# A change to a kernel

A Trainium2 kernel in raw Bass. Each change is traced through the code before it is run; then its result is given, and at the end why.

## The inputs

The reference program's inputs, by name, type and shape:

~~~text
x: float32 [16, 1024, 64]
adj: int32 [1024, 1024]
L0_gnn_W: float32 [64, 64]
L0_gnn_a: float32 [128, 1]
L1_gnn_w0: float32 [1, 1]
L1_gnn_b0: float32 [1]
L1_gnn_wa: float32 [64]
L1_gnn_ba: float32 [64]
L2_gnn_W: float32 [64, 64]
L2_gnn_a: float32 [128, 1]
L3_gnn_Wh: float32 [4, 64, 64]
L3_gnn_bh: float32 [4, 64]
L3_gnn_Wo: float32 [64, 256]
L3_gnn_bo: float32 [64]
L3_gnn_gamma: float32 [64]
L3_gnn_beta: float32 [64]
~~~

## The kernel

This version passes the check below. Parts that the changes do not touch are left out, as marked.

~~~python
from contextlib import ExitStack
import concourse.bass as bass
from concourse import mybir
F32 = mybir.dt.float32
F32R = mybir.dt.float32r
I32 = mybir.dt.int32
ALU = mybir.AluOpType
ACT = mybir.ActivationFunctionType
AX = mybir.AxisListType
BATCH, NODES, DIM = 16, 1024, 64
P = 128
TILES = NODES // P
# ... lines 13 to 16 left out
HEADS = 4
# ... lines 18 to 24 left out
def wait(engine, semaphore, count):
    if not isinstance(count, int) or count > 0:
        engine.wait_ge(semaphore, count)
def over_nodes(column):
    return column.unsqueeze(2).to_broadcast([P, TILES, DIM])
def over_tiles(row):
    return row.unsqueeze(1).to_broadcast([P, TILES, DIM])
def x_rows(ins):
    return ins["x"].rearrange("b (t p) d -> p b t d", p=P)
class Memory:
    def __init__(self, nc, stack, stage):
        self.nc, self.stack, self.stage = nc, stack, stage
        self.semaphores = []
        stack.callback(self.release_semaphores)
    def sbuf(self, name, shape, dtype=F32):
        return self.stack.enter_context(self.nc.sbuf_tensor(f"{self.stage}_{name}", shape, dtype))
    def psum(self, name, shape=(P, NODES), dtype=F32):
        return self.stack.enter_context(self.nc.psum_tensor(f"{self.stage}_{name}", list(shape), dtype))
    def semaphore(self, name):
        self.semaphores.append(self.nc.alloc_semaphore(f"{self.stage}_{name}"))
        return self.semaphores[-1]
# ... lines 46 to 49 left out
class LayerNorm:
    def __init__(self, mem, name, exponent):
        self.exponent = exponent
        self.y = mem.sbuf(f"{name}_y", [P, TILES, DIM])
        self.centred = mem.sbuf(f"{name}_centred", [P, TILES, DIM])
        self.squares = mem.sbuf(f"{name}_squares", [P, TILES, DIM])
        self.sums = mem.sbuf(f"{name}_sums", [P, TILES])
        self.minus_mean = mem.sbuf(f"{name}_minus_mean", [P, TILES])
        self.sum_squares = mem.sbuf(f"{name}_sum_squares", [P, TILES])
        self.variances = mem.sbuf(f"{name}_variances", [P, TILES])
        self.rstd = mem.sbuf(f"{name}_rstd", [P, TILES])
        self.y_ready = mem.semaphore(f"{name}_y_ready")
        self.sums_ready = mem.semaphore(f"{name}_sums_ready")
        self.mean_ready = mem.semaphore(f"{name}_mean_ready")
        self.centred_ready = mem.semaphore(f"{name}_centred_ready")
        self.squares_ready = mem.semaphore(f"{name}_squares_ready")
        self.sum_squares_ready = mem.semaphore(f"{name}_sum_squares_ready")
        self.variance_ready = mem.semaphore(f"{name}_variance_ready")
        self.rstd_ready = mem.semaphore(f"{name}_rstd_ready")
# ... lines 69 to 92 left out
class NodeNorm:
    def __init__(self, mem, name, exponent):
        self.exponent = exponent
        self.y = [mem.sbuf(f"{name}_y{k}", [P, TILES, DIM]) for k in range(2)]
        self.squares = mem.sbuf(f"{name}_squares", [P, TILES, DIM])
        self.sums = mem.sbuf(f"{name}_sums", [P, TILES])
        self.minus_mean = mem.sbuf(f"{name}_minus_mean", [P, TILES])
        self.sum_squares = mem.sbuf(f"{name}_sum_squares", [P, TILES])
        self.variances = mem.sbuf(f"{name}_variances", [P, TILES])
        self.rstd = mem.sbuf(f"{name}_rstd", [P, TILES])
        self.offset = mem.sbuf(f"{name}_offset", [P, TILES])
        self.y_ready = mem.semaphore(f"{name}_y_ready")
        self.sums_ready = mem.semaphore(f"{name}_sums_ready")
        self.mean_ready = mem.semaphore(f"{name}_mean_ready")
        self.sum_squares_ready = mem.semaphore(f"{name}_sum_squares_ready")
        self.variance_ready = mem.semaphore(f"{name}_variance_ready")
        self.rstd_ready = mem.semaphore(f"{name}_rstd_ready")
        self.offset_ready = mem.semaphore(f"{name}_offset_ready")
# ... lines 111 to 138 left out
def setup(nc, ins, keep):
    with ExitStack() as stack:
        mem = Memory(nc, stack, "setup")
        adj = mem.sbuf("adj", [P, TILES, NODES], I32)
        rows = mem.sbuf("rows", [P, TILES, NODES])
        ones = mem.sbuf("ones", [P, P], F32R)
        row_used = mem.sbuf("row_used", [P, 1])
        degree = mem.psum("degree")
        turned = [mem.psum(f"turned{k}") for k in range(2)]
        loaded = [mem.semaphore(f"loaded{t}") for t in range(TILES)]
        consts, masked, turned_full, copied, degree_ready, empty_ready = (
            mem.semaphore(n) for n in ("consts", "masked", "turned_full", "copied", "degree_ready", "empty_ready"))
        adj_v = ins["adj"].rearrange("(t p) j -> p t j", p=P)
        with nc.Block() as block:
            @block.sync
            def _(sp):
# ... lines 155 to 160 stand in the diff
                pool.memset(keep.minus_half[:, :], -0.5).then_inc(consts, 1)
                pool.memset(ones[:, :].bitcast(F32), 1.0).then_inc(consts, 1)
# ... lines 163 to 168 stand in the diff
                pool.wait_ge(consts, 8)
                pool.affine_select(out=keep.ident[:, :], in_=keep.ident[:, :], compare_op=ALU.not_equal, fill=1.0,
                                   base=0, pattern=[[-1, P]], channel_multiplier=1).then_inc(consts, 1)
            @block.vector
            def _(dve):
                for t in range(TILES):
                    dve.wait_ge(loaded[t], 16)
                    dve.tensor_scalar(rows[:, t, :], adj[:, t, :], 0.0, None, ALU.is_gt).then_inc(masked, 1)
                dve.wait_ge(consts, 9)
                dve.wait_ge(degree_ready, 1)
                dve.tensor_scalar(keep.empty[:, :], degree[:, :], 0.0, row_used[:, 0:1], ALU.is_equal, ALU.mult)\
                   .then_inc(empty_ready, 1)
            @block.tensor
            def _(pe):
                pe.wait_ge(consts, 9)
                for i in range(TILES):
                    pe.wait_ge(masked, i + 1)
                    if i >= 2:
                        pe.wait_ge(copied, i - 1)
                    for j in range(TILES):
                        last = pe.transpose(turned[i % 2][:, j * P:(j + 1) * P], rows[:, i, j * P:(j + 1) * P],
                                            keep.ident[:, :])
                    last.then_inc(turned_full, 1)
                pe.wait_ge(copied, TILES)
                for j in range(TILES):
                    for h in range(HALVES):
                        last = pe.matmul(degree[:, h * HALF:(h + 1) * HALF], ones[:, :],
                                         keep.mask[:, j, h * HALF:(h + 1) * HALF],
                                         start=(j == 0), stop=(j == TILES - 1))
                last.then_inc(degree_ready, 1)
            @block.scalar
            def _(act):
                for i in range(TILES):
                    act.wait_ge(turned_full, i + 1)
# ... lines 203 to 217 stand in the diff
        x_turned = sb("x_turned", [P, HALF])
        hidden = sb("hidden", [P, TILES, AUG])
        tile_top = sb("tile_top", [P, 1])
        top_pair = sb("top_pair", [1, 2])
        tops = sb("tops", [P, 2])
        below = sb("below", [P, TILES])
        gain = [sb(f"gain{k}", [P, TILES]) for k in range(2)]
        above = sb("above", [P, NODES])
# ... lines 226 to 232 left out
        expd = sb("expd", [P, TILES, DIM])
        elu = sb("elu", [P, TILES, DIM])
        norm = NodeNorm(mem, "norm", keep.minus_half)
        ps_x = mem.psum("ps_x")
        ps_row = [mem.psum(f"ps_row{k}") for k in range(2)]
        ps_out = mem.psum("ps_out")
        free = HALF + PAIRS * AUG
        turned_cols = slice(free, free + P)
# ... lines 241 to 248 stand in the diff
            sem(n) for n in ("turned_top_full", "minus_top_ready", "pair_ready", "tops_full", "top_ready",
                             "below_ready", "gain_ready", "low_ready",
                             "above_ready", "row_ready"))
        values_ready, total_full, mean_row_ready = (sem(n) for n in ("values_ready", "total_full", "mean_row_ready"))
        weights_ready, weights_used = sem("weights_ready"), sem("weights_used")
        recip_ready, mixed_ready, negated_ready, expd_ready, elu_ready, x_written = (
            sem(n) for n in ("recip_ready", "mixed_ready", "negated_ready", "expd_ready", "elu_ready", "x_written"))
        def slot_cols(k, h):
            at = h * HALF + k * AUG
            return slice(at, at + AUG)
        def rows(h):
            return slice(h * DIM, (h + 1) * DIM)
        def by_tile(psum, a, b):
            return psum[:, :].rearrange("p (t c) -> p t c", c=WIDE)[:, :, a:b]
# ... lines 263 to 272 stand in the diff
            def _(pool):
                for s in range(2):
                    pool.memset(values[s][:, :, AUG:WIDE], 0.0).then_inc(empty_tile, 1)
                    pool.memset(mean_row[s][:, :], 0.0).then_inc(empty_tile, 1)
                pool.wait_ge(empty_tile, 4)
                for s in range(2):
                    pool.memset(mean_row[s][0:1, DIM:AUG], 1.0).then_inc(empty_tile, 1)
                def scale_values(b, s):
                    pool.wait_ge(low_ready, b + 1)
                    wait(pool, weights_used, TILES * (b - 1))
                    pool.tensor_tensor(values[s][:, :, 0:DIM], hidden[:, :, 0:DIM],
                                       values[s][:, :, DIM:AUG].to_broadcast([P, TILES, DIM]), ALU.mult)\
                        .then_inc(values_ready, 1)
                def residual(b):
                    wait(pool, x_written, TILES * (b - 1))
                    pool.wait_ge(elu_ready, b + 1)
                    pool.tensor_tensor(norm.y[(b + 1) % 2][:, :, :], elu[:, :, :], keep.x[:, b, :, :], ALU.add)\
                        .then_inc(norm.y_ready, 1)
                scale_values(0, 0)
                for b in range(BATCH):
                    if b > 1:
                        norm.inverse_deviation(pool, b - 1)
                    if b:
                        residual(b - 1)
                    if b + 1 < BATCH:
                        scale_values(b + 1, (b + 1) % 2)
                norm.inverse_deviation(pool, BATCH - 1)
                residual(BATCH - 1)
                norm.inverse_deviation(pool, BATCH)
            @block.vector
            def _(dve):
                dve.wait_ge(loaded, 64)
                dve.tensor_copy(a_wide[:, 0:1], a_cols[:, 1:2]).then_inc(w_ready, 1)
                dve.tensor_copy(a_wide[:, 1:1 + P], a_cols[:, 0:1].to_broadcast([DIM, P])).then_inc(w_ready, 1)
                dve.wait_ge(w_full, 1)
                for half in range(2):
                    dve.tensor_copy(w_turned[:, half, :], ps_x[0:DIM, 0:DIM]).then_inc(w_ready, 1)
                dve.tensor_copy(w_aug[:, 0:DIM], w[:, :]).then_inc(w_ready, 1)
                dve.wait_ge(prod_full, 1)
                dve.tensor_copy(w_aug[:, DIM:AUG], ps_row[0][:, 0:1]).then_inc(prod_ready, 1)
                dve.tensor_copy(w_wide[:, :], ps_row[0][:, 1:1 + P]).then_inc(prod_ready, 1)
# ... lines 314 to 337 left out
                def divide(b):
                    dve.wait_ge(weights_used, TILES * (b + 1))
                    dve.reciprocal(recip[:, :].unsqueeze(2), by_tile(ps_out, DIM, AUG)).then_inc(recip_ready, 1)
# ... lines 341 to 388 left out
            @block.scalar
            def _(act):
# ... lines 391 to 406 left out
                def factors(b, s):
# ... lines 408 to 419 left out
                    act.activation(values[s][:, :, DIM:AUG], below[:, :].unsqueeze(2), ACT.Exp, scale=SLOPE)\
# ... lines 421 to 456 left out
            @block.tensor
            def _(pe):
                pe.wait_ge(loaded, 64)
                pe.transpose(ps_x[0:DIM, 0:DIM], w[0:DIM, :], keep.ident[0:DIM, 0:DIM]).then_inc(w_full, 1)
                pe.wait_ge(w_ready, 5)
                pe.matmul(ps_row[0][:, 0:P + 1], w_turned[:, :, :].rearrange("c k d -> c (k d)"), a_wide[:, :], start=True, stop=True)\
                  .then_inc(prod_full, 1)
                pe.wait_ge(prod_ready, 2)
# ... lines 465 to 545 left out
def dot_layer(nc, stage, keep, ins, out):
    with ExitStack() as stack:
        mem = Memory(nc, stack, stage)
        sb, sem = mem.sbuf, mem.semaphore
        RING = 4
        PAIRS = HEADS // 2
        SECOND = PAIRS
        CHUNKS = HALF // P
        CAT = HEADS * DIM
        DENS = 2 * NODES // P
        STEPS = PAIRS * TILES + TILES // 2
# ... lines 557 to 572 stand in the diff
        x_high = [sb(f"x_high{k}", [P, NODES], F32R) for k in range(2)]
        x_low = [sb(f"x_low{k}", [P, NODES], F32R) for k in range(2)]
        g_high = [sb(f"g_high{k}", [P, NODES], F32R) for k in range(PAIRS)]
        g_low = [sb(f"g_low{k}", [P, NODES], F32R) for k in range(PAIRS)]
        products = sb("products", [P, NODES], F32R)
        mixture = [sb(f"mixture{k}", [P, NODES]) for k in range(PAIRS)]
        sloped = sb("sloped", [P, NODES])
        cat = [sb(f"cat{k}", [P, NODES]) for k in range(PAIRS)]
# ... lines 581 to 592 left out
        biased = sb("biased", [P, TILES, DIM])
        inner = LayerNorm(mem, "inner", keep.minus_half)
        outer = LayerNorm(mem, "outer", keep.minus_half)
        normed = sb("normed", [P, TILES, DIM])
        gained = outer.centred
        shifted = normed
        dens_out = nc.dram_tensor("dens_out", (PAIRS * BATCH, 2, NODES), F32).ap()
        recip_out = nc.dram_tensor("recip_out", (PAIRS * BATCH, 2, NODES), F32).ap()
# ... lines 601 to 608 stand in the diff
        mixture_ready, dens_sent, dens_back, head_recip_ready, recip_sent, recip_spread = (
            sem(n) for n in ("mixture_ready", "dens_sent", "dens_back", "head_recip_ready", "recip_sent",
                             "recip_spread"))
        heads_full, heads_sloped, cat_ready, cat_scaled, h_plain_ready, values_full, h_values_ready = (
            sem(n) for n in ("heads_full", "heads_sloped", "cat_ready", "cat_scaled", "h_plain_ready", "values_full",
                             "h_values_ready"))
        h_full, h_squares_ready, h_high_ready, h_low_ready, h_high_swapped, h_low_swapped, h_norm_full, h_norm_ready = (
            sem(n) for n in ("h_full", "h_squares_ready", "h_high_ready", "h_low_ready", "h_high_swapped",
                             "h_low_swapped", "h_norm_full", "h_norm_ready"))
        scores_full, exp_ready, weights_ready, weights_used = (
            sem(n) for n in ("scores_full", "exp_ready", "weights_ready", "weights_used"))
        recip_ready, mixed_ready, biased_ready = (sem(n) for n in ("recip_ready", "mixed_ready", "biased_ready"))
        normed_ready, gained_ready, shifted_ready, x_written, stored = (
            sem(n) for n in ("normed_ready", "gained_ready", "shifted_ready", "x_written", "stored"))
# ... lines 623 to 630 left out
        class Step:
            def __init__(self, b, s, first, last, index):
                self.b, self.s, self.first, self.last = b, s, first, last
# ... lines 634 to 640 left out
        class Before(Step):
            def __init__(self, st):
# ... lines 643 to 646 left out
                else:
                    super().__init__(st.b, st.s, st.first, st.last, PAIRS * TILES + st.t - 1 if st.phase == SECOND
                                     else st.phase * TILES + st.t - 1)
        def run_batch(run, b, s, first=False, last=False):
            for index in range(PAIRS * TILES if first else STEPS):
                run(Step(b, s, first, last, index))
        def run_all(run):
            for b in range(BATCH):
                run_batch(run, b, b % 2, first=b == 0, last=b == BATCH - 1)
        final_step = first_step(BATCH)
# ... lines 657 to 672 stand in the diff
                    for h in range(HALVES):
                        sp.dma_start(h_high[rows(1 - h), cols(1)].bitcast(F32), h_high[rows(h), cols(0)].bitcast(F32))\
                          .then_inc(h_high_swapped, 16)
                    sp.wait_ge(h_low_ready, n + 1)
                    for h in range(HALVES):
                        sp.dma_start(h_low[rows(1 - h), cols(1)].bitcast(F32), h_low[rows(h), cols(0)].bitcast(F32))\
                          .then_inc(h_low_swapped, 16)
                def spread_recip(b, pair):
                    n = PAIRS * b + pair
                    sp.wait_ge(mixture_ready, HALVES * (n + 1))
                    for g in range(2):
                        sp.dma_start(dens_out[n, g:g + 1, :], mixture[pair][g * DIM:g * DIM + 1, :])\
                          .then_inc(dens_sent, 16)
                    sp.wait_ge(dens_sent, 32 * (n + 1))
                    sp.dma_start(dens[:, :], dens_out[n, :, :].rearrange("g (p k) -> (g p) k", k=DENS))\
                      .then_inc(dens_back, 16)
                    sp.wait_ge(head_recip_ready, n + 1)
                    sp.dma_start(recip_out[n, :, :].rearrange("g (p k) -> (g p) k", k=DENS), head_recip[:, :])\
                      .then_inc(recip_sent, 16)
                    sp.wait_ge(recip_sent, 16 * (n + 1))
                    wait(sp, cat_scaled, n - 1)
                    for g in range(2):
                        sp.dma_start(recip_wide[pair][rows(g), :], recip_out[n, g:g + 1, :].to_broadcast([DIM, NODES]))\
                          .then_inc(recip_spread, 16)
                def store(n):
                    sp.wait_ge(x_written, n + 1)
                    sp.dma_start(out_v[:, n, :, :], keep.x[:, n, :, :]).then_inc(stored, 16)
                for b in range(BATCH):
                    spread_recip(b, 0)
                    if b:
                        swap(b - 1)
                    if b > 1:
                        store(b - 2)
                    spread_recip(b, 1)
                swap(BATCH - 1)
                store(BATCH - 2)
                store(BATCH - 1)
# ... lines 710 to 716 stand in the diff
                pool.memset(h_values[:, :, 0:1], 1.0).then_inc(set_up, 1)
                pool.memset(ones[:, :].bitcast(F32), 1.0).then_inc(set_up, 1)
                pool.memset(minus_sum[:, :].bitcast(F32), 0.0).then_inc(set_up, 1)
                pool.wait_ge(set_up, 6)
                for h in range(HALVES):
                    pool.memset(minus_sum[rows(h), h * DIM:h * DIM + 1].bitcast(F32), -1.0).then_inc(set_up, 1)
                pool.wait_ge(loaded, 16 * LOADS)
                def stage_x(b, s, used):
                    pool.wait_ge(set_up, SET_UP)
                    wait(pool, weights_used, used)
                    pool.tensor_copy(x_stage[s][:, :, :, 1:DIM], keep.x[:, b, :, 1:DIM].unsqueeze(2)
                                     .to_broadcast([P, TILES, 2, DIM - 1])).then_inc(staged, 1)
                def add_bias(n):
                    pool.wait_ge(mixed_ready, n)
                    pool.tensor_tensor(biased[:, :, :], mixed[:, :, :], over_tiles(rows_in[:, 0, :]), ALU.add)\
                        .then_inc(biased_ready, 1)
                def inner_affine(n):
# ... lines 734 to 738 left out
                    pool.tensor_tensor(gained[:, :, :], normed[:, :, :], over_tiles(rows_in[:, 1, :]), ALU.mult)\
                        .then_inc(gained_ready, 1)
                    pool.wait_ge(gained_ready, n)
                    pool.tensor_tensor(shifted[:, :, :], gained[:, :, :], over_tiles(rows_in[:, 2, :]), ALU.add)\
                        .then_inc(shifted_ready, 1)
                    pool.wait_ge(set_up, SET_UP)
# ... lines 745 to 748 left out
                def write_x(n):
                    outer.inverse_deviation(pool, n)
                    pool.wait_ge(set_up, SET_UP)
# ... lines 752 to 754 left out
                def run(st):
# ... lines 756 to 759 left out
                    if not st.last:
                        stage_x(st.b + 1, 1 - st.s, 0 if st.first else 2 * (first_step(st.b - 1) + PAIRS * TILES))
# ... lines 762 to 765 left out
                pool.wait_ge(set_up, SET_UP)
# ... lines 767 to 777 left out
            @block.vector
            def _(dve):
                dve.wait_ge(loaded, 16 * LOADS)
                for g in range(2):
                    for copy in range(2):
                        dve.tensor_scalar(wh_twice[:, g, copy, :], wh_in[:, g, :], wh_in[:, g, 0:1], None,
                                          ALU.subtract).then_inc(twice_ready, 1)
                dve.tensor_copy(wo_twice[:, :, :, :], wo_in[:, :].rearrange("e (h d) -> e h d", h=HEADS).unsqueeze(2)
                                .to_broadcast([DIM, HEADS, 2, DIM])).then_inc(twice_ready, 1)
                for t in range(TILES):
                    dve.tensor_tensor(keep.mask[:, t, t * P:(t + 1) * P],
                                      keep.mask[:, t, t * P:(t + 1) * P].bitcast(F32), keep.ident[:, :], ALU.max)\
                       .then_inc(built, 1)
                dve.wait_ge(set_up, SET_UP)
                dve.wait_ge(prods_full, 1)
                for h in range(HEADS):
                    at = (h % 2) * HALF + (h // 2) * DIM
                    dve.tensor_copy(form_high[:, h // 2, rows(h % 2)], ps_prep[:, at:at + DIM]).then_inc(form_ready, 1)
                for h in range(HEADS):
                    at = (h % 2) * HALF + (h // 2) * DIM
                    dve.wait_ge(form_ready, h + 1)
                    dve.tensor_tensor(form_low[:, h // 2, rows(h % 2)], ps_prep[:, at:at + DIM],
                                      form_high[:, h // 2, rows(h % 2)].bitcast(F32), ALU.subtract).then_inc(built, 2)
                for h in range(HEADS):
                    at, part = P + h * DIM, rows(h % 2)
                    dve.tensor_tensor(post[part, h // 2, part], ps_prep[part, at:at + DIM], bias_rows[part, h, :],
                                      ALU.add).then_inc(built, 1)
                    dve.tensor_copy(wo_stack[part, h // 2, :], ps_out[part, rows(h)]).then_inc(built, 1)
                dve.wait_ge(built, BUILT)
# ... lines 807 to 842 left out
                def mask_heads(st, half):
                    dve.wait_ge(exp_ready, 4 * st.q + 2 * (half + 1))
                    buf = weights[st.slot + half][:, :].rearrange("p (g n) -> p g n", g=2)
                    dve.tensor_tensor(buf, buf, keep.mask[:, st.t, cols(half)].bitcast(F32).unsqueeze(1)
                                      .to_broadcast([P, 2, HALF]), ALU.mult).then_inc(weights_ready, 1)
# ... lines 848 to 852 left out
                def divide_second(n, used):
                    dve.wait_ge(weights_used, used)
                    sums = ps_out[:, :].rearrange("p (t c) -> p t c", c=WIDE)
                    dve.reciprocal(recip[:, :].unsqueeze(2), sums[:, :, 0:1]).then_inc(recip_ready, 1)
# ... lines 857 to 863 left out
                def run(st):
                    at, ended, b = st.name, st.has_ended, st.b
                    if at == ("s1" if ended else "s3") and not st.first:
# ... lines 867 to 871 left out
                    if at == "r1" and not st.first:
                        lower_h(b - 1)
                    if at == ("r1" if st.first else "r4") and not st.last:
                        lower_x(b + 1, 1 - st.s)
                    if at == ("r2" if st.first else "e1") and not st.last:
                        multiply_g(b + 1, 1 - st.s, 0)
                    if at == ("r4" if st.first else "e3") and not st.last:
                        lower_g(b + 1, 0)
                    if at == ("r7" if st.first else "r6"):
# ... lines 881 to 891 left out
                    if at == "s2" and not st.first and not ended:
                        invert_heads(b - 1, 1)
                    if at == ("s3" if ended else "s5") and not st.first:
# ... lines 895 to 933 left out
            @block.scalar
            def _(act):
# ... lines 936 to 942 left out
                def copy_mixture(b, pair, used):
                    for half in range(HALVES):
                        act.wait_ge(weights_used, used + half)
                        wait(act, heads_full, PAIRS * (b - 1) + pair + 1)
                        wait(act, dens_sent, 32 * (PAIRS * (b - 1) + pair + 1))
                        act.activation(mixture[pair][:, cols(half)], ps_out[:, cols(half)], ACT.Copy)\
# ... lines 949 to 969 left out
                def exp_heads(st):
                    for half in range(HALVES):
                        act.wait_ge(scores_full, 2 * st.q + half + 1)
                        wait(act, weights_used, st.item + half + 1 - RING)
                        act.activation(weights[st.slot + half][:, :], ps_scores[half][:, :], ACT.Exp)\
# ... lines 975 to 980 left out
                def run(st):
# ... lines 982 to 986 left out
                    if at == "s0" and not st.first and not ended:
                        copy_mixture(b - 1, 1, st.item - 1)
                    if at == ("s0" if ended else "s2") and not st.first:
# ... lines 990 to 996 left out
                    if at == "r0" and not st.first:
                        round_h(b - 1)
                    if at == "r1" and not st.first:
                        copy_h_norm(b - 1)
                    if at == "r2" and not st.first:
                        copy_h_values(b - 1, st.item - 2 * (st.phase * TILES + st.t))
                    if at == ("r0" if st.first else "r3") and not st.last:
# ... lines 1004 to 1006 left out
                    if at == ("r6" if st.first else "r5"):
# ... lines 1008 to 1010 left out
                    if at == ("r3" if st.first else "e2") and not st.last:
                        round_g(b + 1, 0)
                act.wait_ge(set_up, SET_UP)
                act.wait_ge(built, BUILT)
# ... lines 1015 to 1029 left out
            @block.tensor
            def _(pe):
                pe.wait_ge(twice_ready, 5)
                pe.wait_ge(loaded, 16 * LOADS)
                for h in range(HEADS):
# ... lines 1035 to 1041 left out
                for h in range(HEADS):
                    last = pe.transpose(ps_out[:, rows(h)], wo_twice[:, h, :, :].rearrange("e k d -> e (k d)"),
                                        keep.ident[0:DIM, 0:DIM])
                last.then_inc(prods_full, 1)
                pe.wait_ge(built, BUILT)
                pe.wait_ge(set_up, SET_UP)
# ... lines 1048 to 1072 left out
                def make_heads(b, pair):
                    pe.wait_ge(mixture_ready, HALVES * (PAIRS * b + pair + 1))
                    for half in range(HALVES):
                        last = pe.matmul(ps_prep[:, cols(half)], post[:, pair, :], mixture[pair][:, cols(half)],
# ... lines 1077 to 1095 left out
                def scores_heads(st, after_heads):
# ... lines 1097 to 1100 left out
                    for half in range(HALVES):
                        wait(pe, exp_ready, 4 * st.q - (2 if after_heads and half == 0 else 0))
                        for g in range(2):
                            pe.matmul(ps_scores[half][:, cols(g)], x_high[s][rows(g), nodes],
                                      g_high[pair][rows(g), cols(half)], start=True, stop=False)
                        for g in range(2):
                            pe.matmul(ps_scores[half][:, cols(g)], x_low[s][rows(g), nodes],
                                      g_high[pair][rows(g), cols(half)], start=False, stop=False)
                        for g in range(2):
                            last = pe.matmul(ps_scores[half][:, cols(g)], x_high[s][rows(g), nodes],
                                             g_low[pair][rows(g), cols(half)], start=False, stop=True)
# ... lines 1112 to 1136 left out
                def multiply_heads(st):
                    if st.t == 0 and st.phase == 0 and not st.first:
                        if st.has_ended:
                            pe.wait_ge(mixed_ready, st.b - 1)
                        else:
                            pe.wait_ge(mixture_ready, HEADS * st.b)
                    if st.t == 0 and st.phase == 1:
                        pe.wait_ge(mixture_ready, HEADS * st.b + 2)
                    for half in range(HALVES):
                        pe.wait_ge(weights_ready, st.item + half + 1)
                        for g in range(2):
                            last = pe.matmul(ps_out[rows(g), cols(half)], x_stage[st.s][:, st.t, g, :],
                                             weights[st.slot + half][:, cols(g)], start=(st.t == 0),
# ... lines 1150 to 1165 left out
                def multiply(st):
                    if st.phase == SECOND:
                        multiply_second(st.q, st.slot, st.b - 1, st.t,
                                        lambda: pe.wait_ge(mixture_ready, HEADS * (st.b + 1)))
                    else:
                        multiply_heads(st)
                def jobs(st):
                    at, ended, b, s = st.name, st.has_ended, st.b, st.s
                    if at == ("s0" if ended else "s2") and not st.first:
# ... lines 1175 to 1183 left out
                    if at == "r0" and not st.first:
                        pe.wait_ge(g_low_ready, PAIRS * b + 2)
                        make_h(b - 1)
                    if at == "r1" and not st.first:
                        norm_h(b - 1)
                    if at == "r2" and not st.first:
                        turn_values(b - 1)
                    if at == ("r0" if st.first else "r3") and not st.last:
                        pe.wait_ge(g_low_ready, PAIRS * b + 2)
                        if not st.first:
# ... lines 1194 to 1196 left out
                    if at == ("r2" if st.first else "e1") and not st.last:
                        if not st.first:
                            pe.wait_ge(cat_ready, PAIRS * b + 1)
                        make_g(b + 1, 1 - s, 0)
                    if at == ("r3" if st.first else "e2") and not st.last:
                        norm_g(b + 1, 0)
                    if at == ("r6" if st.first else "r5"):
                        if st.first:
# ... lines 1205 to 1211 left out
                def run(st):
                    starts_all = st.starts and st.first
# ... lines 1214 to 1235 left out
                        scores_second(final_step + p, b, p, False)
                    if p:
                        multiply_second(final_step + p - 1, (2 * p - 2) % RING, b, p - 1,
                                        lambda: pe.wait_ge(mixed_ready, b))
def feature_layer(nc, stage, keep, ins):
    with ExitStack() as stack:
        mem = Memory(nc, stack, stage)
        sb, sem = mem.sbuf, mem.semaphore
# ... lines 1244 to 1252 stand in the diff
        soft = [sb(f"soft{k}", [P, TILES, DIM]) for k in range(2)]
        feat = [sb(f"feat{k}", [P, TILES, DIM]) for k in range(2)]
        product = [sb(f"product{k}", [P, TILES, DIM]) for k in range(2)]
        tile_top = sb("tile_top", [P, DIM])
        top = sb("top", [DIM, 1])
        top_biased = sb("top_biased", [DIM, 1])
        top_square = sb("top_square", [DIM, DIM])
        shifted = sb("shifted", [P, TILES, DIM])
# ... lines 1261 to 1264 left out
        logs = sb("logs", [P, TILES, DIM])
        near = sb("near", [P, TILES, DIM])
        nearly_one = sb("nearly_one", [P, TILES, DIM])
        minus_mixed = sb("minus_mixed", [P, TILES, DIM])
        mixed = sb("mixed", [P, TILES, DIM])
        norm = LayerNorm(mem, "norm", keep.minus_half)
        ps_top = mem.psum("ps_top", (P, HALF))
        ps_wide = mem.psum("ps_wide", (P, HALF))
# ... lines 1273 to 1279 stand in the diff
            sem(n) for n in ("feat_ready", "product_ready", "tile_top_ready", "top_full", "top_ready",
                             "biased_ready", "square_ready", "wide_full"))
        shifted_ready, exp_ready, exact_ready, high_ready, rest_ready = (
            sem(n) for n in ("shifted_ready", "exp_ready", "exact_ready", "high_ready", "rest_ready"))
        total_full, count_ready, totals_ready, totals_low_ready = (
            sem(n) for n in ("total_full", "count_ready", "totals_ready", "totals_low_ready"))
        out_full, turned_ready, back_full, logs_ready, near_ready, one_ready, minus_ready, mixed_ready, x_written = (
            sem(n) for n in ("out_full", "turned_ready", "back_full", "logs_ready", "near_ready", "one_ready",
# ... lines 1288 to 1292 left out
        def values_of(h):
            return ps_back[h][:, :].rearrange("p (t c) -> p t c", c=BOTH)[:, :, 0:DIM]
        def weights_of(h):
            return ps_back[h][:, :].rearrange("p (t c) -> p t c", c=BOTH)[:, :, DIM:BOTH]
        def run_all(step):
            for k in range(-3, BATCH + 3):
                step(k)
        def has(b):
            return 0 <= b < BATCH
# ... lines 1302 to 1315 stand in the diff
                    pool.memset(totals[k][:, :].bitcast(F32), 0.0).then_inc(count_ready, 1)
                pool.wait_ge(count_ready, 2)
                for k in range(2):
                    pool.memset(totals[k][0:1, DIM:BOTH].bitcast(F32), float(NODES)).then_inc(count_ready, 1)
                pool.wait_ge(loaded, 64)
                pool.wait_ge(count_ready, 4)
                def add_feat(b, s):
                    pool.wait_ge(soft_ready, b + 1)
# ... lines 1324 to 1326 left out
                def score_nodes(b, s):
                    pool.wait_ge(feat_ready, b + 1)
                    wait(pool, shifted_ready, b - 1)
                    pool.tensor_tensor(product[s][:, :, :], feat[s][:, :, :], over_tiles(factor_row[:, :]), ALU.mult)\
# ... lines 1331 to 1361 left out
            @block.vector
            def _(dve):
                dve.wait_ge(loaded, 64)
                dve.wait_ge(count_ready, 4)
                dve.tensor_scalar(scalars[:, 2:3], scalars[:, 0:1], INV_SQRT2, None, ALU.mult)\
                   .then_inc(scale_ready, 1)
# ... lines 1368 to 1371 left out
                def find_top(b):
# ... lines 1373 to 1376 left out
                    dve.tensor_scalar(top_biased[:, :], top[:, :], bias_col[:, 0:1], bias_col[:, 0:1], ALU.add,
# ... lines 1378 to 1427 left out
            @block.scalar
            def _(act):
                act.preload_act_table_set("natural_log_exp_and_others")
                act.wait_ge(scale_ready, 1)
# ... lines 1432 to 1507 left out
            @block.tensor
            def _(pe):
# ... lines 1510 to 1565 left out
                run_all(step)
class Keep:
    def __init__(self, mem):
        self.x = mem.sbuf("x", [P, BATCH + 1, TILES, DIM])
        self.first_x_loaded = mem.semaphore("first_x_loaded")
        self.x_loaded = mem.semaphore("x_loaded")
        self.mask = mem.sbuf("mask", [P, TILES, NODES], F32R)
        self.empty = mem.sbuf("empty", [P, NODES], F32R)
# ... lines 1574 to 1586 stand in the diff
def kernel(**inputs):
    import numpy as np
    import concourse.bacc as bacc
    from concourse.bass_utils import run_bass_kernel_spmd
    nc = bacc.Bacc("TRN2", target_bir_lowering=False, num_devices=1)
    arrays, ins = {}, {}
    for name in INPUTS:
        a = np.ascontiguousarray(inputs[name])
        arrays[f"in_{name}"] = a
        ins[name] = nc.dram_tensor(f"in_{name}", a.shape, mybir.dt.from_np(a.dtype), kind="ExternalInput").ap()
    out = nc.dram_tensor("out", (BATCH, NODES, DIM), F32, kind="ExternalOutput").ap()
    build(nc, ins, out)
    result = run_bass_kernel_spmd(nc, [arrays], core_ids=[0])
    return result.results[0]["out"]
~~~

## The check

Each version is built for the chip and then run in the instruction-level simulator with its race detector on. The run must end, and the outputs must be finite and agree with the reference within bounds. A version can fail by a data race, a semaphore race, a deadlock, NaN or inf, wrong values, a read of memory that it has not written, or a refusal by the build. The simulator fills memory that was never written with NaN and refuses most reads of bytes that still belong to an earlier tile. The race detector takes semaphore waits and drains, with what follows from them, as order. Queue order serves between TensorE's matmuls and transposes, except in the row-tile case below; on another engine it does not order a compute instruction's write after an earlier compute instruction's read, whatever the distance. It also counts as data races, when nothing orders them, two engines on one PSUM bank and 32-partition quadrant, reads included; two matmuls from different row tiles of one tiling mode into one bank and quadrant; and two Pool instructions in which different Q7 cores both read or both write the same 16 partitions, the cores being counted from each operand's start partition. A wait on an engine's compute instruction covers its earlier compute instructions. Most reads of SBUF or PSUM bytes last written under another tensor's name are refused, padding included.

## Change 1, to the kernel above

~~~diff
--- before.py
+++ after.py
@@ -155,6 +155,31 @@
                 for t in range(TILES):
                     sp.dma_start(adj[:, t, :], adj_v[:, t, :]).then_inc(loaded[t], 16)
                 sp.dma_start(keep.x[:, 0:2, :, :], x_rows(ins)[:, 0:2, :, :]).then_inc(keep.first_x_loaded, 16)
+                for layer, (w_name, a_name) in enumerate((("L0_gnn_W", "L0_gnn_a"), ("L2_gnn_W", "L2_gnn_a"))):
+                    for half in range(2):
+                        sp.dma_start(keep.w[layer][half * DIM:(half + 1) * DIM, :], ins[w_name])\
+                          .then_inc(keep.additive_loaded[layer], 16)
+                    for k in range(2):
+                        sp.dma_start(keep.a_cols[layer][:, k:k + 1], ins[a_name][k * DIM:(k + 1) * DIM, :])\
+                          .then_inc(keep.additive_loaded[layer], 16)
+                sp.dma_start(keep.scalars[:, 0:1], ins["L1_gnn_w0"].to_broadcast([P, 1])).then_inc(keep.feature_loaded, 16)
+                sp.dma_start(keep.scalars[:, 1:2], ins["L1_gnn_b0"].unsqueeze(0).to_broadcast([P, 1]))\
+                  .then_inc(keep.feature_loaded, 16)
+                sp.dma_start(keep.factor_row[:, :], ins["L1_gnn_wa"].unsqueeze(0).to_broadcast([P, DIM]))\
+                  .then_inc(keep.feature_loaded, 16)
+                sp.dma_start(keep.bias_col[:, :], ins["L1_gnn_ba"].unsqueeze(1)).then_inc(keep.feature_loaded, 16)
+                for g in range(2):
+                    sp.dma_start(keep.wh_in[:, g, :], ins["L3_gnn_Wh"][2 * g:2 * g + 2, :, :]
+                                 .rearrange("h d c -> (h d) c")).then_inc(keep.dot_loaded, 16)
+                sp.dma_start(keep.wo_in[:, :], ins["L3_gnn_Wo"]).then_inc(keep.dot_loaded, 16)
+                for k, name in enumerate(("L3_gnn_bo", "L3_gnn_gamma", "L3_gnn_beta")):
+                    sp.dma_start(keep.rows_in[:, k, :], ins[name].unsqueeze(0).to_broadcast([P, DIM]))\
+                      .then_inc(keep.dot_loaded, 16)
+                sp.wait_ge(keep.bias_cleared, 1)
+                for h in range(HEADS):
+                    at = (h % 2) * DIM
+                    sp.dma_start(keep.bias_rows[at:at + 1, h, :], ins["L3_gnn_bh"][h:h + 1, :])\
+                      .then_inc(keep.dot_loaded, 16)
             @block.gpsimd
             def _(pool):
                 pool.memset(keep.ident[:, :], 0.0).then_inc(consts, 1)
@@ -163,6 +188,7 @@
                 pool.memset(keep.ones[:, :], 1.0).then_inc(consts, 1)
                 pool.memset(keep.x[:, BATCH, :, :], 0.0).then_inc(consts, 1)
                 pool.memset(row_used[:, :], 0.0).then_inc(consts, 1)
+                pool.memset(keep.bias_rows[:, :, :], 0.0).then_inc(keep.bias_cleared, 1)
                 pool.wait_ge(consts, 6)
                 for row in (0, LOW):
                     pool.memset(row_used[row:row + 1, :], 1.0).then_inc(consts, 1)
@@ -203,15 +229,14 @@
                     act.activation(keep.mask[:, :, i * P:(i + 1) * P],
                                    turned[i % 2][:, :].rearrange("j (t i) -> j t i", i=P), ACT.Copy)\
                        .then_inc(copied, 1)
-def additive_layer(nc, stage, keep, w_in, a_in, x_in=None):
+def additive_layer(nc, stage, keep, layer, x_in=None):
     with ExitStack() as stack:
         mem = Memory(nc, stack, stage)
         sb, sem = mem.sbuf, mem.semaphore
         RING = 4
         PAIRS = TILES // 2
-        w = sb("w", [P, DIM])
+        w, a_cols, loaded = keep.w[layer], keep.a_cols[layer], keep.additive_loaded[layer]
         w_turned = sb("w_turned", [DIM, 2, DIM])
-        a_cols = sb("a_cols", [DIM, 2])
         a_wide = sb("a_wide", [DIM, P + 1])
         w_aug = sb("w_aug", [P, AUG])
         w_wide = sb("w_wide", [P, P])
@@ -241,8 +266,8 @@
         tops_cols = slice(free + P, free + P + 2)
         total_cols = slice(free + P + 2, free + P + 2 + DIM)
         empty_tile = sem("empty_tile")
-        loaded, w_full, w_ready, prod_full, prod_ready = (
-            sem(n) for n in ("loaded", "w_full", "w_ready", "prod_full", "prod_ready"))
+        w_full, w_ready, prod_full, prod_ready = (
+            sem(n) for n in ("w_full", "w_ready", "prod_full", "prod_ready"))
         x_full, x_ready, tile_top_ready, s1_full, hidden_full, hidden_ready = (
             sem(n) for n in ("x_full", "x_ready", "tile_top_ready", "s1_full", "hidden_full", "hidden_ready"))
         turned_top_full, minus_top_ready, pair_ready, tops_full, top_ready, below_ready, gain_ready, low_ready, above_ready, row_ready = (
@@ -263,10 +288,6 @@
         with nc.Block() as block:
             @block.sync
             def _(sp):
-                for half in range(2):
-                    sp.dma_start(w[half * DIM:(half + 1) * DIM, :], w_in).then_inc(loaded, 16)
-                for k in range(2):
-                    sp.dma_start(a_cols[:, k:k + 1], a_in[k * DIM:(k + 1) * DIM, :]).then_inc(loaded, 16)
                 if x_in is not None:
                     sp.dma_start(keep.x[:, 2:BATCH, :, :], x_in[:, 2:BATCH, :, :]).then_inc(keep.x_loaded, 16)
             @block.gpsimd
@@ -557,16 +578,14 @@
         LOADS = 6 + HEADS
         SET_UP = 8
         BUILT = TILES + 2 * HEADS + 2 * HEADS
-        wh_in = sb("wh_in", [P, 2, DIM])
+        wh_in, wo_in, rows_in, bias_rows = keep.wh_in, keep.wo_in, keep.rows_in, keep.bias_rows
+        loaded = keep.dot_loaded
         wh_twice = sb("wh_twice", [P, 2, 2, DIM])
-        bias_rows = sb("bias_rows", [P, HEADS, DIM])
         form_high = sb("form_high", [P, PAIRS, P], F32R)
         form_low = sb("form_low", [P, PAIRS, P], F32R)
         post = sb("post", [P, PAIRS, P])
-        wo_in = sb("wo_in", [DIM, CAT])
         wo_twice = sb("wo_twice", [DIM, HEADS, 2, DIM])
         wo_stack = sb("wo_stack", [P, PAIRS, DIM])
-        rows_in = sb("rows_in", [P, 3, DIM])
         minus_sum = sb("minus_sum", [P, P], F32R)
         ones = sb("ones", [P, P], F32R)
         x_stage = [sb(f"x_stage{k}", [P, TILES, 2, DIM]) for k in range(2)]
@@ -601,8 +620,8 @@
         ps_scores = [mem.psum(f"ps_scores{k}") for k in range(2)]
         ps_out = mem.psum("ps_out")
         ps_prep = mem.psum("ps_prep")
-        loaded, bias_cleared, set_up, twice_ready, prods_full, form_ready, built = (
-            sem(n) for n in ("loaded", "bias_cleared", "set_up", "twice_ready", "prods_full", "form_ready", "built"))
+        set_up, twice_ready, prods_full, form_ready, built = (
+            sem(n) for n in ("set_up", "twice_ready", "prods_full", "form_ready", "built"))
         staged, x_full, x_high_ready, x_low_ready = (sem(n) for n in ("staged", "x_full", "x_high_ready", "x_low_ready"))
         g_full, products_ready, norm_full, g_high_ready, g_low_ready = (
             sem(n) for n in ("g_full", "products_ready", "norm_full", "g_high_ready", "g_low_ready"))
@@ -657,16 +676,6 @@
         with nc.Block() as block:
             @block.sync
             def _(sp):
-                for g in range(2):
-                    sp.dma_start(wh_in[:, g, :], ins["L3_gnn_Wh"][2 * g:2 * g + 2, :, :]
-                                 .rearrange("h d c -> (h d) c")).then_inc(loaded, 16)
-                sp.dma_start(wo_in[:, :], ins["L3_gnn_Wo"]).then_inc(loaded, 16)
-                for k, name in enumerate(("L3_gnn_bo", "L3_gnn_gamma", "L3_gnn_beta")):
-                    sp.dma_start(rows_in[:, k, :], ins[name].unsqueeze(0).to_broadcast([P, DIM])).then_inc(loaded, 16)
-                sp.wait_ge(bias_cleared, 1)
-                for h in range(HEADS):
-                    at = (h % 2) * DIM
-                    sp.dma_start(bias_rows[at:at + 1, h, :], ins["L3_gnn_bh"][h:h + 1, :]).then_inc(loaded, 16)
                 out_v = out.rearrange("b (t p) d -> p b t d", p=P)
                 def swap(n):
                     sp.wait_ge(h_high_ready, n + 1)
@@ -710,7 +719,6 @@
                 sp.wait_ge(stored, 16 * BATCH)
             @block.gpsimd
             def _(pool):
-                pool.memset(bias_rows[:, :, :], 0.0).then_inc(bias_cleared, 1)
                 for s in range(2):
                     pool.memset(x_stage[s][:, :, :, 0:1], 1.0).then_inc(set_up, 1)
                 pool.memset(post[:, :, :], 0.0).then_inc(set_up, 1)
@@ -1244,9 +1252,7 @@
         BOTH = 2 * DIM
         HALVES = 2
         HALF_TILES = TILES // HALVES
-        scalars = sb("scalars", [P, 3])
-        factor_row = sb("factor_row", [P, DIM])
-        bias_col = sb("bias_col", [DIM, 1])
+        scalars, factor_row, bias_col, loaded = keep.scalars, keep.factor_row, keep.bias_col, keep.feature_loaded
         scaled = sb("scaled", [P, TILES, DIM])
         positive = [sb(f"positive{k}", [P, TILES, DIM]) for k in range(2)]
         decayed = sb("decayed", [P, TILES, DIM])
@@ -1273,7 +1279,7 @@
         ps_total = mem.psum("ps_total", (P, HALF))
         ps_out = [mem.psum(f"ps_out{k}", (P, HALF)) for k in range(HALVES)]
         ps_back = [mem.psum(f"ps_back{k}", (P, HALF)) for k in range(HALVES)]
-        loaded, scale_ready = sem("loaded"), sem("scale_ready")
+        scale_ready = sem("scale_ready")
         scaled_ready, positive_ready, decayed_ready, soft_ready = (
             sem(n) for n in ("scaled_ready", "positive_ready", "decayed_ready", "soft_ready"))
         feat_ready, product_ready, tile_top_ready, top_full, top_ready, biased_ready, square_ready, wide_full = (
@@ -1302,14 +1308,6 @@
         def side(b):
             return b % 2
         with nc.Block() as block:
-            @block.sync
-            def _(sp):
-                sp.dma_start(scalars[:, 0:1], ins["L1_gnn_w0"].to_broadcast([P, 1])).then_inc(loaded, 16)
-                sp.dma_start(scalars[:, 1:2], ins["L1_gnn_b0"].unsqueeze(0).to_broadcast([P, 1]))\
-                  .then_inc(loaded, 16)
-                sp.dma_start(factor_row[:, :], ins["L1_gnn_wa"].unsqueeze(0).to_broadcast([P, DIM]))\
-                  .then_inc(loaded, 16)
-                sp.dma_start(bias_col[:, :], ins["L1_gnn_ba"].unsqueeze(1)).then_inc(loaded, 16)
             @block.gpsimd
             def _(pool):
                 for k in range(2):
@@ -1574,13 +1572,26 @@
         self.ident = mem.sbuf("ident", [P, P])
         self.ones = mem.sbuf("ones", [P, P])
         self.minus_half = mem.sbuf("minus_half", [P, TILES])
+        self.w = [mem.sbuf(f"w{k}", [P, DIM]) for k in range(2)]
+        self.a_cols = [mem.sbuf(f"a_cols{k}", [DIM, 2]) for k in range(2)]
+        self.scalars = mem.sbuf("scalars", [P, 3])
+        self.factor_row = mem.sbuf("factor_row", [P, DIM])
+        self.bias_col = mem.sbuf("bias_col", [DIM, 1])
+        self.wh_in = mem.sbuf("wh_in", [P, 2, DIM])
+        self.wo_in = mem.sbuf("wo_in", [DIM, HEADS * DIM])
+        self.rows_in = mem.sbuf("rows_in", [P, 3, DIM])
+        self.bias_rows = mem.sbuf("bias_rows", [P, HEADS, DIM])
+        self.additive_loaded = [mem.semaphore(f"additive_loaded{k}") for k in range(2)]
+        self.feature_loaded = mem.semaphore("feature_loaded")
+        self.dot_loaded = mem.semaphore("dot_loaded")
+        self.bias_cleared = mem.semaphore("bias_cleared")
 def build(nc, ins, out):
     with ExitStack() as stack:
         keep = Keep(Memory(nc, stack, "keep"))
         setup(nc, ins, keep)
-        additive_layer(nc, "first", keep, ins["L0_gnn_W"], ins["L0_gnn_a"], x_rows(ins))
+        additive_layer(nc, "first", keep, 0, x_rows(ins))
         feature_layer(nc, "second", keep, ins)
-        additive_layer(nc, "third", keep, ins["L2_gnn_W"], ins["L2_gnn_a"])
+        additive_layer(nc, "third", keep, 1)
         dot_layer(nc, "fourth", keep, ins, out)
 INPUTS = ["x", "adj", "L0_gnn_W", "L0_gnn_a", "L1_gnn_w0", "L1_gnn_b0", "L1_gnn_wa", "L1_gnn_ba", "L2_gnn_W",
           "L2_gnn_a", "L3_gnn_Wh", "L3_gnn_bh", "L3_gnn_Wo", "L3_gnn_bo", "L3_gnn_gamma", "L3_gnn_beta"]
~~~

### Trace

1. The hunks in order.
- H1, setup SP: adds DMAs into `keep.w`, `keep.a_cols` (`additive_loaded[layer]`), `keep.scalars`, `factor_row`, `bias_col` (`feature_loaded`), `wh_in`, `wo_in`, `rows_in` (`dot_loaded`), then `sp.wait_ge(keep.bias_cleared, 1)` and four DMAs into `keep.bias_rows`.
- H2, setup Pool: adds `memset(keep.bias_rows)` with an increment of `keep.bias_cleared`.
- H3: `additive_layer` takes `layer`; `w`, `a_cols`, `loaded` come from `keep`.
- H4, H5: the local `loaded` and the four additive DMAs go.
- H6, H7: `dot_layer` takes four buffers and `loaded` from `keep`; local `loaded` and `bias_cleared` go.
- H8, H9: the dot DMAs, their `bias_cleared` wait and the Pool memset go.
- H10 to H12: `feature_layer` takes three buffers and `loaded` from `keep`; its SP block goes.
- H13: `Keep` allocates the buffers and five semaphores; `build` passes 0 and 1.

2. Additive counts. Layer 0 issues two DMAs into `w[0]` (partitions 0:64 and 64:128) and two into `a_cols[0]` (columns 0 and 1), 4 × 16 = 64 on `additive_loaded[0]`. Layer 1 does the same on `additive_loaded[1]`. The readers have `dve.wait_ge(loaded, 64)` and `pe.wait_ge(loaded, 64)`. Can different increments meet 64? The Trainium skill, DMA: Bandwidth & Descriptors, warns that with a shared semaphore a partial count can be filled by a later DMA, and that only the full increment means the data landed. Here 64 is the total of everything posted on that semaphore, so all four DMAs are needed. The two layers have separate semaphores, so the third stage does not pass on the first stage's count. Names match the old call: index 0 is `L0_gnn_W`/`L0_gnn_a`, index 1 is `L2_gnn_W`/`L2_gnn_a`.

3. Additive reads. `pe.transpose(..., w[0:DIM, :], ...)` follows PE's wait; `dve.tensor_copy(a_wide[:, 0:1], a_cols[:, 1:2])` and `dve.tensor_copy(w_aug[:, 0:DIM], w[:, :])` follow DVE's wait. All of `w` [128, 64] and `a_cols` [64, 2] are written under their own names. No printed line writes them again.

4. Feature counts. Four DMAs give 64; `pool.wait_ge(loaded, 64)` and `dve.wait_ge(loaded, 64)` ask for the total. `scalars` has three columns and DMAs fill only 0 and 1. Column 2 comes from `dve.tensor_scalar(scalars[:, 2:3], scalars[:, 0:1], INV_SQRT2, ...)`, after the wait, and ACT starts with `act.wait_ge(scale_ready, 1)`, which follows from DVE's wait. The DVE write touches bytes no DMA touches. The removed SP block held no waits, only DMAs.

5. Dot counts. Two `wh_in` + one `wo_in` + three `rows_in` + four `bias_rows` = 10 DMAs = 160. `LOADS = 6 + HEADS` = 10, and `16 * LOADS` = 160 on Pool, DVE and PE. The count agrees and is again the full total.

6. Memset against DMA on `bias_rows`. The memset covers [128, 4, 64]. The DMAs run h=0 at partition 0, h=1 at 64, h=2 at 0, h=3 at 64, each into its own column block h, so no two overlap. `sp.wait_ge(keep.bias_cleared, 1)` precedes them, and the single increment sits on the memset itself. The reader `bias_rows[part, h, :]` on DVE follows `dve.wait_ge(loaded, 16 * LOADS)`, which covers the DMAs and, through SP's wait, the memset's zeros in the other partitions.

7. Can SP's new wait hang? The printed Pool instructions ahead of the new memset are memsets with no wait, so `bias_cleared` reaches 1 without depending on SP. The `adj` DMAs are issued before the wait, so DVE's `loaded[t]` waits are unaffected.

8. `consts` with the new neighbour. Increments before `pool.wait_ge(consts, 6)`: `ident`, `minus_half`, `ones`, `keep.ones`, `keep.x[:, BATCH]`, `row_used` = 6. The new memset increments `bias_cleared`, so 6, then 8 after the two row memsets, then 9 after `affine_select` stay as they were. On Pool's cores: the new memset starts at partition 0 over 128 partitions, as do its predecessors, so each core writes its own 16 partitions. The follower `memset(row_used[LOW:LOW + 1])` starts at another partition, so core 0 writes partition `LOW`, and `consts >= 6` covers instructions up to the `row_used` memset, not the new memset after it. Is this a cross-core write conflict? The two instructions write different tensors, `keep.bias_rows` and `row_used`, so no byte is shared. The check's wording on different cores writing the same 16 partitions is listed among data races without naming bytes, which leaves a doubt.

9. The same shape elsewhere, to size that doubt. In `dot_layer`, `pool.wait_ge(set_up, 6)` counts two `x_stage`, `post`, `h_values`, `ones`, `minus_sum` = 6, so every full-height memset is complete before `memset(minus_sum[rows(h), ...])` starts at partition 64. In `additive_layer` the narrow memsets start at partition 0. In the old setup, `consts >= 6` also covered all six memsets before the `LOW` row. So the author always had all earlier Pool writes complete before an offset write, and the new memset is the first printed one left outside such a wait.

10. Following it. For `row = 0`, core 0 writes partition 0, the same core as in the `bias_rows` memset. For `row = LOW`, the core counted from the operand's start is core 0, while in the `bias_rows` memset partition `LOW` belongs to core `LOW // 16`. The value of `LOW` is in lines left out. If `LOW` is 16 or more, two different cores write the same 16-partition group, and Pool has no wait on `bias_cleared` in between. The Trainium skill, GPSIMD Engine Reference, states that consecutive Pool instructions are no barrier between cores. The check's rule includes two reads of the same 16 partitions, which cannot be a conflict over bytes, so it reads as a rule on partitions regardless of tensor. An engine write starting at a partition other than 0, named separately from row 0, points to 32, 64 or 96.

11. H9 removal. The dot Pool queue now starts with the `x_stage` memsets; `set_up` never counted the removed memset, so `SET_UP = 8` (6 + 2) holds. The removed SP wait guarded only the moved DMAs.

12. Space. `keep` grows per partition by 512 + 16 + 12 + 256 + 4 + 512 + 1024 + 768 + 1024 = 4128 bytes before padding. `dot_layer` frees 3328 of these, a net 800 bytes. Its total cannot be formed because allocations are left out. DMAs still in flight at the end of setup target `keep` tensors and `keep` semaphores, which outlive the stage, like `first_x_loaded`.

13. Weighing. Counts, names and first writes close in steps 2 to 7. One pair stays open: `pool.memset(keep.bias_rows[:, :, :], 0.0)` and `pool.memset(row_used[row:row + 1, :], 1.0)` at `LOW`, with only `pool.wait_ge(consts, 6)` between them, which stops one instruction short. It is met in setup, before anything else. The forecast is a data race between Pool cores; it passes only if `LOW` is below 16 or the rule needs shared bytes.

Verdict before the run: it fails with a data race (chance of passing: 42 in 100).

### Result

The version failed with a data race.

~~~text
RaceCondition: Serialization hazard (Pool instruction with Q7 core 2 writing SBUF partitions 32-47 then Pool instruction with Q7 core 0 writing SBUF partitions 32-47): the earlier instruction is Pool instruction #11 and engine Pool is only synchronized with Pool instructions through #10 when the current instruction issues; two Q7 cores both reading, or both writing, the same 16 SBUF partitions at the same time can corrupt data and hang the Pool engine (seen on trn2 hardware). Make the Pool engine wait for the earlier instruction's completion before it issues the current one.
Earlier instruction:
I-92 :  PL Memset out=[dt.float32@keep_bias_rows_set:[[256, 128], [1, 256]]] mode=Const constant=0  update:S[keep_bias_cleared]++1
Current instruction:
I-95 :  PL Memset out=[dt.float32@setup_row_used_set+32:[[1, 1], [1, 1]]] mode=Const constant=1065353216  update:S[setup_consts]++1
~~~

## Trying a fix

Step 10 found this: #11 is the `keep.bias_rows` memset, core 2 on partitions 32-47; core 0 then writes `row_used` at 32, so `LOW` is 32. `consts >= 6` reaches only #10. Pool must also wait for `keep.bias_cleared`, the memset's own increment, leaving every `consts` count unchanged.

~~~diff
--- before.py
+++ after.py
@@ -191,4 +191,5 @@
                 pool.memset(keep.bias_rows[:, :, :], 0.0).then_inc(keep.bias_cleared, 1)
                 pool.wait_ge(consts, 6)
+                pool.wait_ge(keep.bias_cleared, 1)
                 for row in (0, LOW):
                     pool.memset(row_used[row:row + 1, :], 1.0).then_inc(consts, 1)
~~~

The wait makes the memset on all 128 partitions complete before either `row_used` row is written, so no two cores overlap. It cannot hang: the memset stands earlier in Pool's queue and waits for nothing. SP's wait for the same count stays satisfied, and no space is added. What remains is a fault hidden behind this one, in left-out readers or in DMAs that outlive setup; the printed counts 64, 64 and 160 close, which favours a pass. Chance of passing: 89 in 100.

The patched version passed the check.

The pass confirms that the added wait closes the reported pair and that no second fault was hidden behind it in this check; the patched version was not run on a chip. The patch cures the fault and keeps the whole change. It gives up the overlap of the `bias_rows` memset with the two `row_used` row writes. Moving that memset above the full `row_used` memset would let `consts` at 6 cover it, which was not run.

## Why change 1 failed

The deciding rule comes from the check and the message: it goes by partitions, and the two tensors share no byte. Before the change, `consts` at 6 covered all six earlier memsets and so protected the `LOW` write. The message says such an overlap can corrupt data and hang Pool on trn2. This kernel was not run on a chip.

The trace in hindsight. Step 10 decided it. Two steps hold words that are too wide, neither of which bears on the verdict. Step 9 says that all earlier Pool writes were always complete before an offset write, but in the old setup the row 0 memset of `row_used` already stood before the `LOW` one with no wait between them; it was harmless because it writes partition 0, outside the group 32-47. Step 4 says that ACT starts with its `scale_ready` wait, but `act.preload_act_table_set` stands before it. Step 10 rested on `LOW`, which is left out, and guessed 32, 64 or 96; step 12 could not form the total. The result settles both doubts of step 13: `LOW` is 32, giving core 32 // 16 = 2, and the rule needs no shared bytes, which also closes the doubt in step 8. The patched version shows that the space of step 12 fits and that the counts 64, 64 and 160 pass the check.

To carry over. When a Pool instruction is added before a same-engine wait that counts one semaphore, check that the wait covers it, above all when it increments a different semaphore. Compare its operands with those of the Pool instructions that no wait or drain orders against it: where the operands start at different partitions, two different cores must not both write, or both read, the same 16 partitions, even in different tensors.
